# A change to a kernel

A Trainium2 kernel in raw Bass. Each change is traced through the code before it is run; then its result is given, and at the end why.

## The inputs

From the reference program:

~~~python
kernel_name = 'mk_flamingo_gated_d1_seqx_r8_662c69'
~~~

The reference program's inputs, by name, type and shape:

~~~text
x: float32 [16, 128, 256]
ctx_2048: float32 [16, 128, 256]
g_xattn: float32 [1]
g_ffn: float32 [1]
L0_xattn_Wq: float32 [256, 256]
L0_xattn_bq: float32 [256]
L0_xattn_Wkv: float32 [256, 512]
L0_xattn_bkv: float32 [512]
L0_xattn_Wp: float32 [256, 256]
L0_xattn_bp: float32 [256]
L0_ffn_router_w: float32 [32, 256]
L0_ffn_expert_bias: float32 [32]
L0_ffn_gate_w: float32 [32, 128, 256]
L0_ffn_up_w: float32 [32, 128, 256]
L0_ffn_down_w: float32 [32, 256, 128]
L0_ffn_shared_gate_w: float32 [128, 256]
L0_ffn_shared_up_w: float32 [128, 256]
L0_ffn_shared_down_w: float32 [256, 128]
~~~

## The kernel

This version passes the check below. Parts that the changes do not touch are left out, as marked.

~~~python
from contextlib import ExitStack
import numpy as np
import concourse.bass as bass
from concourse import mybir
ALU = mybir.AluOpType
ACT = mybir.ActivationFunctionType
AX = mybir.AxisListType
F32 = mybir.dt.float32
BF16 = mybir.dt.bfloat16
F16 = mybir.dt.float16
U8 = mybir.dt.uint8
U16 = mybir.dt.uint16
I32 = mybir.dt.int32
U32 = mybir.dt.uint32
P = 128
ROUND = 1.5 * 2.0 ** 23
OFFSET = 1024.0
class Stage:
    def __init__(self, sem, step=1):
        self.sem, self.step, self.count = sem, step, 0
    def mark(self, instruction):
        instruction.then_inc(self.sem, self.step)
        self.count += self.step
        return self.sem, self.count
class Engine:
    def __init__(self, eng):
        self.eng, self.seen = eng, {}
    def need(self, *steps):
        for step in steps:
            if step is None:
                continue
            sem, value = step
            if self.seen.get(id(sem), 0) < value:
                self.seen[id(sem)] = value
                self.eng.wait_ge(sem, value)
        return self.eng
def build(nc, io):
    T, D = io["x"].shape
    H, HD = 16, D // 16
    E, K = io["router_wT"].shape[1], 4
    I = io["experts"].shape[1] // (E + 1) // (3 * D // P)
    NT, C = T // P, D // P
    PAIRS = H // 2
    REGION = T + P
    NTILE = (T * K - E) // P + E
    BIG = float(2 ** 17)
    SENT = -3.0e38
    FE = 2 * C * I + D
    LN255 = float(np.log(np.float64(255.0)))
    with ExitStack() as ctx:
        scopes = [ctx]
        def sb(name, shape, dt=F32):
            return scopes[-1].enter_context(nc.sbuf_tensor(name, shape, dt))
        def open_scope():
            scopes.append(ExitStack())
        def close_scope():
            scopes.pop().close()
        def stage(name, step=1):
            return Stage(ctx.enter_context(nc.semaphore(name)), step)
        pe, dve, act, pool, sp = (Engine(e) for e in (nc.tensor, nc.vector, nc.scalar, nc.gpsimd, nc.sync))
        x_sb = sb("x_sb", [P, NT, D])
        xn = sb("xn", [P, NT, D])
        wp = sb("wp", [P, C, D])
        rows = sb("rows", [1, 3 * D + 2])
        bv = sb("bv", [P, C])
        wr = sb("wr", [P, C, E])
        eb = sb("eb", [1, E])
        bias_e = sb("bias_e", [P, E])
        x2T = sb("x2T", [P, C, T])
        before = sb("before", [P, P], BF16)
        ones_sq = sb("ones_sq", [P, P], BF16)
        region0 = sb("region0", [P, E])
        key0 = sb("key0", [P, E])
        iota_i = sb("iota_i", [P, E], I32)
        lane_i = sb("lane_i", [P, 1], I32)
        lane = sb("lane", [P, 1])
        token_i = sb("token_i", [P, NT], I32)
        token = sb("token", [P, NT])
        load = sb("load", [P, E], BF16)
        pos_i = sb("pos_i", [P, NT, K], I32)
        score_e = sb("score_e", [P, NT, E])
        keys = sb("keys", [P, NT, E])
        top_keys = sb("top_keys", [P, NT, 8])
        share = sb("share", [P, NT, K])
        ones = sb("ones", [1, P])
        ident = sb("ident", [P, P])
        ident_b = sb("ident_b", [P, P], BF16)
# ... lines 88 to 96 stand in the diff
        neg_sq = sb("neg_sq", [P, NT, H])
        open_scope()
        wq = sb("wq", [P, C, D])
        wkv = sb("wkv", [P, C, 2 * D])
        xT = sb("xT", [P, C, T])
        cT = x2T
        vT = xn[:].rearrange("p n d -> p (n d)").rearrange("p (c t) -> p c t", c=C)
        ld_x = stage("ld_x", 16)
        ld_w = stage("ld_w", 16)
        ld_c = stage("ld_c", 16)
        ld_l = stage("ld_l", 16)
        got_x = ld_x.mark(nc.sync.dma_start(x_sb[:], io["x"].rearrange("(n p) d -> p n d", p=P)))
        for src, dst in ((io["wq"], wq), (io["wkv"], wkv)):
            got_w = ld_w.mark(nc.sync.dma_start(dst[:], src.rearrange("(c p) d -> p c d", p=P)))
        got_w = ld_w.mark(nc.sync.dma_start(rows[:], io["rows"]))
        got_w = ld_w.mark(nc.sync.dma_start(bv[:], io["bv"]))
        got_c = ld_c.mark(nc.scalar.dma_start(cT[:], io["ctxT"].rearrange("(c p) t -> p c t", p=P)))
        got_l = ld_l.mark(nc.scalar.dma_start(wp[:], io["wp"].rearrange("(c p) d -> p c d", p=P)))
        got_l = ld_l.mark(nc.scalar.dma_start(wr[:], io["router_wT"].rearrange("(c p) e -> p c e", p=P)))
        got_l = ld_l.mark(nc.scalar.dma_start(eb[:], io["expert_bias"]))
        consts = stage("consts")
        made = consts.mark(nc.gpsimd.memset(ident[:], 0.0))
        pool.need(made)
        made = consts.mark(nc.gpsimd.affine_select(out=ident[:], in_=ident[:], compare_op=ALU.not_equal, fill=1.0,
                                                   base=0, pattern=[[-1, P]], channel_multiplier=1))
        pool.need(made)
        consts.mark(nc.gpsimd.tensor_copy(ident_b[:], ident[:]))
        got_const = consts.mark(nc.gpsimd.memset(ones[:], 1.0))
        consts.mark(nc.gpsimd.memset(ones_sq[:], 1.0))
        consts.mark(nc.gpsimd.memset(load[:], 0.0))
        consts.mark(nc.gpsimd.iota(iota_i[:], pattern=[[REGION, E]], base=0, channel_multiplier=0))
        consts.mark(nc.gpsimd.iota(lane_i[:], pattern=[[0, 1]], base=0, channel_multiplier=1))
        consts.mark(nc.gpsimd.iota(token_i[:], pattern=[[P, NT]], base=0, channel_multiplier=1))
        pool.need((consts.sem, consts.count))
        consts.mark(nc.gpsimd.tensor_copy(token[:], token_i[:]))
        consts.mark(nc.gpsimd.tensor_copy(region0[:], iota_i[:]))
        consts.mark(nc.gpsimd.tensor_copy(lane[:], lane_i[:]))
        pool.need((consts.sem, consts.count))
# ... lines 135 to 141 stand in the diff
        sp.need(consts_all)
        slots_clear = st_e.mark(nc.sync.dma_start(io["slots"].rearrange("(p n) o -> p (n o)", p=P),
                                                      v_corr[:].rearrange("p n d -> p (n d)").bitcast(F32)[:, 0:E * REGION // P]))
        chain = stage("chain")
        def then(instruction):
            dve.need(chain.mark(instruction))
        root_s = stage("root_s")
        def first_inverse_root(out, var, tmp, y, n):
            then(nc.vector.tensor_scalar(tmp, var, 1e-5, None, ALU.add))
            act.need((chain.sem, chain.count))
            got = root_s.mark(nc.scalar.activation(y, tmp, ACT.Sqrt))
            dve.need(got)
            then(nc.vector.reciprocal(out, y))
            then(nc.vector.tensor_tensor(out, out, tmp, ALU.mult))
            then(nc.vector.tensor_tensor(out, out, y, ALU.add))
# ... lines 157 to 163 left out
        normed = stage("normed")
        def layer_norm():
            for n in range(NT):
                ins = nc.vector.bn_stats(stats[:, n, :], x_sb[:, n, :])
            then(ins)
            for n in range(NT):
                ins = nc.vector.bn_aggr(mv[:, n, :], stats[:, n, :])
            then(ins)
            first_inverse_root(rstd[:], mv[:, :, 1], root_t[:], root_y[:], NT)
            steps = []
# ... lines 174 to 179 left out
        free = {}
        def bank(k):
            return banks[:, k, :]
        def turn(src, dst, ready):
            out = []
            for g in range(NT // 2):
                k = g % 2
                pe.need(got_const, ready[2 * g], ready[2 * g + 1], free.get(k))
                for c in range(C):
                    for n in range(2):
                        ins = nc.tensor.transpose(bank(k)[:, (2 * c + n) * P:(2 * c + n + 1) * P],
                                                  src[:, 2 * g + n, c * P:(c + 1) * P], ident[:])
                got = turned.mark(ins)
                act.need(got)
                step = turned_out.mark(nc.scalar.copy(dst[:, :, 2 * g * P:(2 * g + 2) * P],
# ... lines 195 to 201 left out
        ins = nc.tensor.matmul(bank(6)[:, 2:2 + E], ones[:], eb[:], start=True, stop=True)
# ... lines 203 to 205 left out
        free[6] = gate_step
# ... lines 207 to 222 left out
        def did(name, instruction):
            return in_setup[name].mark(instruction)
        def project(n):
            what, g = items[n]
            k = (n + 2) % SLOT_BANKS
            row, w, src, src_step = (1, wkv, cT, got_c) if what == "k" else (0, wq, xT, xT_steps[g])
            pe.need(src_step, got_w, got_const, free.get(k))
            for m in range(2):
# ... lines 231 to 233 left out
                ins = nc.tensor.matmul(o, ones[:], rows[:, row * D:(row + 1) * D], start=False, stop=True)
            projected[n] = proj.mark(ins)
        def quantise(n):
# ... lines 237 to 241 left out
            scale = 1.0 if what == "k" else 0.25
# ... lines 243 to 255 left out
        def fill_slots(n):
# ... lines 257 to 266 left out
            a = did("pool", nc.gpsimd.tensor_tensor(kfull[b], x, sk[:, b].unsqueeze(3).broadcast_to([P, 2, H, HD]), ALU.mult))
            act.need(a, q4_read.get(n - 2))
            a = did("act", nc.scalar.copy(hi, kfull[b]))
            pool.need(a)
            a = did("pool", nc.gpsimd.tensor_tensor(x, kfull[b], hi, ALU.subtract))
            act.need(a)
            a = did("act", nc.scalar.copy(mid, x))
            pool.need(a)
            cut_done[n] = did("pool", nc.gpsimd.tensor_tensor(lo, x, mid, ALU.subtract))
        whole = {}
        def turn_item(n):
            what, g = items[n]
            b = n % 2
            for m in range(2):
                k2 = 4 + m
                t0 = (2 * g + m) * P
                pe.need(cut_done[n], *free.get(k2, ()))
                tb = bank(k2).bitcast(BF16)
                for pair in range(PAIRS):
                    ins = nc.tensor.transpose(tb[:, pair * P:(pair + 1) * P],
                                              q4[:, b, m, 2 * pair:2 * pair + 2, :, :].rearrange("p h s d -> p (h s d)"),
                                              ident_b[:])
                a = turn4.mark(ins)
                q4_read[n] = a
                act.need(a)
                tb = tb.rearrange("p (c t) -> p c t", c=PAIRS)
                if what == "k":
# ... lines 294 to 312 stand in the diff
                for t in range(T // 512):
                    k = 6 + t % 2
                    pe.need(free.get(k), got_w, got_c)
                    for d in range(C):
                        ins = nc.tensor.matmul(bank(k), wkv[:, d, D + c * P:D + (c + 1) * P],
                                               cT[:, d, t * 512:(t + 1) * 512], start=(d == 0), stop=(d == C - 1))
                    act.need(vproj.mark(ins), (turned.sem, turned.count))
                    free[k] = vout.mark(nc.scalar.activation(vT[:, c, t * 512:(t + 1) * 512], bank(k), ACT.Identity,
                                                             bias=bv[:, c:c + 1]))
        def quantise_v():
            dve.need((vout.sem, vout.count))
            then(nc.vector.tensor_reduce(vmax[:], vT, AX.X, ALU.max, apply_absolute_value=True))
            then(nc.vector.tensor_scalar(sv[:], vmax[:], 1.0 / 127.0, 1e-8, ALU.mult, ALU.max))
            then(nc.vector.reciprocal(rv[:], sv[:]))
            for c in range(C):
                ins = nc.vector.tensor_scalar(vT[:, c, :], vT[:, c, :], rv[:, c:c + 1], 127.0, ALU.mult, ALU.min)
            then(ins)
            then(nc.vector.tensor_scalar(vT, vT, -127.0, ROUND, ALU.max, ALU.add))
            dve.need(zeroed)
            then(nc.vector.tensor_scalar(vTi, vT, ROUND, None, ALU.subtract))
        def turn_v(g):
            k = 6 + g % 2
            pe.need(v_round, free.get(k))
            tb = bank(k).bitcast(BF16)
            for n in range(4):
                for c in range(C):
                    ins = nc.tensor.transpose(tb[:, (2 * n + c) * P:(2 * n + c + 1) * P],
# ... lines 340 to 344 left out
        def sum_v(g):
            k = 6 + g % 2
            pe.need(free.get(k))
            for n in range(4):
                ins = nc.tensor.matmul(bank(k)[0:2, (n // 2) * D:(n // 2 + 1) * D], ones_b[:], v_int[:, 4 * g + n, :],
# ... lines 350 to 354 left out
            free[k] = (chain.sem, chain.count)
# ... lines 356 to 364 left out
        steps = layer_norm()
# ... lines 366 to 368 left out
        for n in range(len(items)):
# ... lines 370 to 372 left out
            if n == 1:
                quantise_v()
                v_round = (chain.sem, chain.count)
                for c in range(C):
                    ins = nc.vector.tensor_scalar(wp[:, c, :], wp[:, c, :], sv[:, c:c + 1], None, ALU.mult)
                then(ins)
                wp_scaled = (chain.sem, chain.count)
            if 2 <= n < 2 + NT // 4:
                turn_v(n - 2)
                if n == 1 + NT // 4:
                    pool.need((turn4.sem, turn4.count))
                    zeroed_all.append(did("pool", nc.gpsimd.memset(vTi, 0.0)))
                    pe.need((in_setup["act"].sem, in_setup["act"].count))
# ... lines 386 to 393 left out
        setup_over = [(in_setup[e].sem, in_setup[e].count) for e in ("dve", "pool", "act")]
        k_ready = q_ready = v_ready = setup_over[2]
        v_ready2 = setup_over[0]
        close_scope()
        NB = 4
        NW = 3
        words = sb("words", [P, NW, T], U16)
        pT = sb("pT", [P, NB, NT, P], F16)
# ... lines 402 to 405 left out
        nbias = sb("nbias", [P, MR])
        psums = sb("psums", [P, NT, H, 2])
        norm = sb("norm", [P, NT, H])
        pool.need(*setup_over)
        filled = consts.mark(nc.gpsimd.memset(words[:], 0x6400))
        free.clear()
        heads_out = xn
        s_mm, s_max, s_two, s_neg, s_bias, s_exp = (stage(n) for n in ("s_mm", "s_max", "s_two", "s_neg", "s_bias", "s_exp"))
        s_sc, s_pv = stage("s_sc"), stage("s_pv")
        s_turn = [stage(f"s_turn{n}", 16) for n in range(NB)]
        U = NT * H
        scored, maxd, scored2, expd, turnd, pvd, biasd, normd = ({} for _ in range(8))
        bytes_of = words[:].bitcast(U8).rearrange("p b (t two) -> p b t two", two=2)
# ... lines 419 to 425 stand in the diff
            scored[j] = s_mm.mark(score(bank(j % 2), u, m * 512))
        def do_max(u, m):
            j = 4 * u + m
            dve.need(scored[j], biasd.get(u - MR))
            maxd[j] = s_max.mark(nc.vector.tensor_reduce(hmax[:, u % MR, m:m + 1], bank(j % 2), AX.X, ALU.max))
        def do_bias(u):
            t, h = divmod(u, H)
            r = u % MR
            two = slice(r, r + 2)
            dve.need(maxd[4 * u + 7], biasd.get(u - MR))
            pool.need(s_two.mark(nc.vector.tensor_reduce(umax[:, two], hmax[:, two, :], AX.X, ALU.max)))
            pool.need(expd.get(2 * (u + 1 - MR) + 1), q_ready)
            pool.need(s_neg.mark(nc.gpsimd.tensor_tensor(nb_t[:, two], umax[:, two], neg_sq[:, t, h:h + 2], ALU.mult)))
            biasd[u] = biasd[u + 1] = s_bias.mark(nc.gpsimd.tensor_scalar(nbias[:, two], nb_t[:, two], LN255, None, ALU.add))
        def do_scores_exp(u, half):
            j = 2 * u + half
            pe.need(expd.get(j - 2), free.get(3 + 2 * (j % 2)), free.get(4 + 2 * (j % 2)))
            for m in range(2):
                ins = score(bank(3 + 2 * (j % 2) + m), u, (2 * half + m) * 512)
            scored2[j] = s_sc.mark(ins)
        def do_exp(u, half):
            t, h = divmod(u, H)
            j = 2 * u + half
            b0 = 3 + 2 * (j % 2)
            act.need(scored2[j], biasd[u], filled, turnd.get(u - NW))
            expd[j] = s_exp.mark(nc.scalar.activation(
# ... lines 452 to 457 left out
        def do_pv(u, half):
# ... lines 459 to 461 left out
            for kt in range(half * NT // 2, (half + 1) * NT // 2):
                ins = nc.tensor.matmul(bank(7)[:, cols], pT[:, u % NB, kt, :], v_int[:, kt, cols],
# ... lines 464 to 466 left out
            step = s_pv.mark(ins)
            if half == 1:
                pvd[u] = step
        by = {name: stage(f"by_{name}") for name in ("pe", "dve", "act", "pool")}
        queue = {"pe": pe, "dve": dve, "act": act, "pool": pool}
        def does(name, instruction):
            return by[name].mark(instruction)
# ... lines 474 to 488 left out
        st_xn = stage("st_xn", 16)
# ... lines 490 to 505 left out
        def pool_ops(*instructions):
            for make in instructions:
                step = does("pool", make())
# ... lines 509 to 527 left out
        def write_bank2(*instructions, last=True):
            pe.need(bank2["read"])
            for make in instructions:
                ins = make()
# ... lines 532 to 590 left out
        def choose_experts(t):
# ... lines 592 to 642 left out
            a = read_bank2("dve", lambda: nc.vector.scalar_tensor_tensor(
                out=keys[:, t, :], in0=half_b[:, 0:E], scalar=-1.0, in1=key0[:], op0=ALU.mult, op1=ALU.add))
            yield
            pool.need(a, ranked)
            a = does("pool", nc.gpsimd.tensor_tensor(keys[:, t, :], keys[:, t, :], mask_b[:], ALU.mult))
            does("pool", nc.gpsimd.tensor_tensor(load[:], load[:], mask_b[:], ALU.add))
            yield from later(2)
            dve.need(a)
            a = does("dve", nc.vector.max(top_keys[:, t, :], keys[:, t, :]))
            yield
            pool.need(a)
            pool_ops(lambda: nc.gpsimd.tensor_scalar(pos_i[:, t, :], top_keys[:, t, 0:K], -1.0, BIG, ALU.mult, ALU.add))
            yield
            pool.need(slots_clear)
            for k in range(K):
                st_x.mark(nc.gpsimd.indirect_dma_start(
                    out=io["slots"], out_offset=bass.IndirectOffsetOnAxis(ap=pos_i[:, t, k:k + 1].bitcast(U32), axis=0),
                    in_=token[:, t:t + 1], in_offset=None))
                yield from later(2)
        projecting, logit_read, logit_ready = [False], [None], {}
        def by_now(name):
            return by[name].sem, by[name].count
        x2T_ready = {}
        to_close, to_route = [], []
        def advance():
            if to_close and next(to_close[0][1], "over") == "over":
                t, _ = to_close.pop(0)
# ... lines 670 to 675 stand in the diff
            for half in range(2):
                if i < U:
                    do_scores_max(i, 2 * half)
                    do_max(i, 2 * half)
                if 0 <= a < U:
                    do_scores_exp(a, half)
                    do_exp(a, half)
                advance()
                if i < U:
                    do_scores_max(i, 2 * half + 1)
                    do_max(i, 2 * half + 1)
                if v >= 0:
                    do_pv(v, half)
                if v >= 0 and v % H == H - 1:
                    do_norm_scale(v // H) if half == 0 else do_norm(v // H)
                if half == 0:
                    advance()
            if i < U and i % 2 == 1:
# ... lines 694 to 719 stand in the diff
        le = sb("le", [P, E])
        tmp = sb("tmp", [P, E])
        tile_no = sb("tile_no", [P, 1])
# ... lines 723 to 741 stand in the diff
        then(nc.vector.tensor_copy(ends[0][:], ntile[:]))
        step, q = 1, 0
        while step < E:
            nc.vector.tensor_copy(ends[1 - q][:, 0:step], ends[q][:, 0:step])
            then(nc.vector.tensor_tensor(ends[1 - q][:, step:E], ends[q][:, step:E], ends[q][:, 0:E - step], ALU.add))
            step, q = 2 * step, 1 - q
        end = ends[q]
        then(nc.vector.tensor_scalar(s1[:, 0:1], end[:, E - 1:E], -1.0, None, ALU.add))
        then(nc.vector.tensor_scalar(tile_no[:], lane[:], s1[:, 0:1], None, ALU.min))
        then(nc.vector.tensor_scalar(le[:], end[:], tile_no[:], None, ALU.is_le))
        then(nc.vector.tensor_reduce(e_t[:], le[:], AX.X, ALU.add))
        then(nc.vector.tensor_tensor(tmp[:], le[:], end[:], ALU.mult))
        then(nc.vector.tensor_reduce(s1[:, 1:2], tmp[:], AX.X, ALU.max))
        then(nc.vector.tensor_scalar(first[:], tile_no[:], s1[:, 1:2], None, ALU.subtract))
# ... lines 756 to 782 stand in the diff
        top_k = top_keys[:, :, 0:K]
# ... lines 784 to 942 stand in the diff
            if k == K - 1:
                sp.need(acc[-1])
                st_o.mark(nc.sync.dma_start(io["out"].rearrange("(n p) d -> n p d", p=P)[t], x_sb[:, t, :]))
        sp.need((st_o.sem, st_o.count))
        close_scope()
def kernel(x, ctx_2048, g_xattn, g_ffn, L0_xattn_Wq, L0_xattn_bq, L0_xattn_Wkv, L0_xattn_bkv, L0_xattn_Wp,
           L0_xattn_bp, L0_ffn_router_w, L0_ffn_expert_bias, L0_ffn_gate_w, L0_ffn_up_w, L0_ffn_down_w,
           L0_ffn_shared_gate_w, L0_ffn_shared_up_w, L0_ffn_shared_down_w):
    import concourse.bacc as bacc
    from concourse.bass_utils import run_bass_kernel_spmd as run
# ... lines 953 to 961 stand in the diff
    experts = np.concatenate(parts + [down.transpose(2, 0, 1)], axis=2).reshape(128, -1)
    arrays = {
        "x": n(x).reshape(-1, D),
        "ctxT": n(ctx_2048).reshape(-1, D).T,
        "wq": n(L0_xattn_Wq), "wkv": n(L0_xattn_Wkv), "wp": n(L0_xattn_Wp),
        "rows": np.concatenate([n(L0_xattn_bq), bkv[:D], n(L0_xattn_bp), n(g_xattn).reshape(1),
                                n(g_ffn).reshape(1)])[None, :],
        "bv": bkv[D:].reshape(-1, 128).T,
        "router_wT": n(L0_ffn_router_w).T,
        "expert_bias": n(L0_ffn_expert_bias)[None, :],
        "experts": experts,
    }
    arrays = {k: np.ascontiguousarray(a) for k, a in arrays.items()}
    nc = bacc.Bacc("TRN2", target_bir_lowering=False, num_devices=1)
    io = {k: nc.dram_tensor(f"in_{k}", a.shape, mybir.dt.from_np(a.dtype), kind="ExternalInput").ap()
          for k, a in arrays.items()}
    T = arrays["x"].shape[0]
    io["out"] = nc.dram_tensor("out_y", (T, D), F32, kind="ExternalOutput").ap()
    E, K = arrays["router_wT"].shape[1], 4
    io["slots"] = nc.dram_tensor("slots", (E * (T + 128), 1), F32, kind="Internal").ap()
    io["x_norm"] = nc.dram_tensor("x_norm", (T, D), F32, kind="Internal").ap()
    io["y_rows"] = nc.dram_tensor("y_rows", (((T * K - E) // 128 + E) * 128, D), F32, kind="Internal").ap()
    build(nc, io)
    r = run(nc, [{f"in_{k}": a for k, a in arrays.items()}], core_ids=[0])
    return r.results[0]["out_y"].reshape(x.shape)
~~~

## The check

Each version is built for the chip and then run in the instruction-level simulator with its race detector on. The run must end, and the outputs must be finite and agree with the reference within bounds. A version can fail by a data race, a semaphore race, a deadlock, NaN or inf, wrong values, a read of memory that it has not written, or a refusal by the build. The simulator fills memory that was never written with NaN and refuses most reads of bytes that still belong to an earlier tile. The race detector takes semaphore waits and drains, with what follows from them, as order. Queue order serves between TensorE's matmuls and transposes, except in the row-tile case below; on another engine it does not order a compute instruction's write after an earlier compute instruction's read, whatever the distance. It also counts as data races, when nothing orders them, two engines on one PSUM bank and 32-partition quadrant, reads included; two matmuls from different row tiles of one tiling mode into one bank and quadrant; and two Pool instructions in which different Q7 cores both read or both write the same 16 partitions, the cores being counted from each operand's start partition. A wait on an engine's compute instruction covers its earlier compute instructions. Most reads of SBUF or PSUM bytes last written under another tensor's name are refused, padding included.

## Change 1, to the kernel above

~~~diff
--- before.py
+++ after.py
@@ -88,9 +88,13 @@
         gates = sb("gates", [P, 2])
         banks = ctx.enter_context(nc.psum_tensor("banks", [P, 8, 512], F32))
         open_scope()
-        qT = sb("qT", [P, H, T], BF16)
-        kT = sb("kT", [P, PAIRS, T], BF16)
-        v_int = sb("v_int", [P, NT, D], BF16)
+        arena = sb("arena", [P, (NT * H * P + PAIRS * T + NT * D) // 2])
+        Q_END, K_END = NT * H * P, NT * H * P + PAIRS * T
+        arena_b = arena[:].bitcast(BF16)
+        qT = arena_b[:, 0:Q_END].rearrange("p (t h q) -> p t h q", t=NT, h=H)
+        kT = arena_b[:, Q_END:K_END].rearrange("p (c t) -> p c t", c=PAIRS)
+        v_int = arena_b[:, K_END:K_END + NT * D].rearrange("p (n d) -> p n d", n=NT)
+        W = arena[:, 0:(E + 1) * FE].rearrange("p (e f) -> p e f", e=E + 1)
         v_corr = sb("v_corr", [P, NT // 2, D], F16)
         minus_offset = sb("minus_offset", [P, P], F16)
         sq = sb("sq", [P, NT, H])
@@ -135,7 +139,7 @@
         consts.mark(nc.gpsimd.tensor_scalar(key0[:], region0[:], -1.0, BIG, ALU.mult, ALU.add))
         consts.mark(nc.gpsimd.affine_select(out=before[:], in_=ones_sq[:], compare_op=ALU.is_gt, fill=0.0,
                                             base=0, pattern=[[1, P]], channel_multiplier=-1))
-        zeroed = consts.mark(nc.gpsimd.memset(qT[:], 0.0))
+        zeroed = consts.mark(nc.gpsimd.memset(arena_b[:, 0:Q_END], 0.0))
         consts.mark(nc.gpsimd.memset(v_corr[:], 0.0))
         consts_all = consts.mark(nc.gpsimd.memset(minus_offset[:], -OFFSET))
         st_e = stage("st_e", 16)
@@ -294,19 +298,19 @@
                     free[k2] = (did("act", nc.scalar.copy(kT[:, :, t0:t0 + P], tb)),)
                 elif m == 0:
                     act.need(*zeroed_all)
-                    did("act", nc.scalar.copy(qT[0:64, 0:H:2, t0:t0 + P], tb[0:64]))
-                    free[k2] = (did("act", nc.scalar.copy(qT[64:P, 1:H:2, t0:t0 + P], tb[64:P])),)
+                    did("act", nc.scalar.copy(qT[0:64, 2 * g + m, 0:H:2, :], tb[0:64]))
+                    free[k2] = (did("act", nc.scalar.copy(qT[64:P, 2 * g + m, 1:H:2, :], tb[64:P])),)
                 else:
                     act.need(*zeroed_all)
-                    x1 = did("act", nc.scalar.copy(qT[0:64, 0:H:2, t0:t0 + P], tb[0:64]))
+                    x1 = did("act", nc.scalar.copy(qT[0:64, 2 * g + m, 0:H:2, :], tb[0:64]))
                     dve.need(a, *zeroed_all)
-                    free[k2] = (x1, did("dve", nc.vector.tensor_copy(qT[64:P, 1:H:2, t0:t0 + P], tb[64:P])))
+                    free[k2] = (x1, did("dve", nc.vector.tensor_copy(qT[64:P, 2 * g + m, 1:H:2, :], tb[64:P])))
         vproj = stage("vproj")
         vout = stage("vout")
         vmax = sb("vmax", [P, C])
         sv = sb("sv", [P, C])
         rv = sb("rv", [P, C])
-        vTi = qT[:, H - 2:H, :]
+        vTi = qT[:, NT - 2:NT].rearrange("p t h q -> p t (h q)")
         ones_b = sb("ones_b", [P, 2], BF16)
         def project_v():
             for c in range(C):
@@ -419,7 +423,7 @@
         word_f16 = words[:].bitcast(F16)
         def score(out, u, k0):
             t, h = divmod(u, H)
-            return nc.tensor.matmul(out, qT[:, h, t * P:(t + 1) * P], kT[:, h // 2, k0:k0 + 512], start=True, stop=True)
+            return nc.tensor.matmul(out, qT[:, t, h, :], kT[:, h // 2, k0:k0 + 512], start=True, stop=True)
         def do_scores_max(u, m):
             j = 4 * u + m
             pe.need(*setup_over, maxd.get(j - 2), free.get(j % 2))
@@ -670,6 +674,17 @@
                 to_route.append(choose_experts(t))
             if to_route and next(to_route[0], "over") == "over":
                 to_route.pop(0)
+        ld_w2 = [stage(f"ld_w2_{n}", 16) for n in range(2)]
+        slots_got, slots_asked = [], [0]
+        def load_weights(tiles_over, steps):
+            n = slots_asked[0]
+            if n <= E and (n + 1) * FE * 4 <= tiles_over * H * P * 2:
+                ask_weights(steps)
+        def ask_weights(steps):
+            n = slots_asked[0]
+            sp.need(*steps)
+            slots_got.append(ld_w2[n % 2].mark(nc.sync.dma_start(W[:, n, :], io["experts"][:, n * FE:(n + 1) * FE])))
+            slots_asked[0] += 1
         LAG_X, LAG_V = 3, 6
         for i in range(U + LAG_V):
             a, v = i - LAG_X, i - LAG_V
@@ -694,26 +709,128 @@
                 do_bias(i - 1)
             if 0 <= a < U:
                 do_turn(a)
+                t_over = a // H
+                if t_over > 0 and a % 4 in (1, 3) and a % H > LAG_X:
+                    load_weights(t_over, (scored2[2 * t_over * H - 1], scored[4 * t_over * H - 1]))
             if v >= 0 and v % H == H - 1:
                 to_close.append((v // H, close_layer(v // H)))
             advance()
+        over = (maxd[4 * U - 1], expd[2 * U - 1], normd[NT - 1], turnd[U - 1], pvd[U - 1])
+        sp.need(*over)
+        while slots_asked[0] <= E:
+            ask_weights(over)
+        pe.need(*over)
+        dve.need(*over)
+        act.need(*over)
+        room = words[:].rearrange("p b t -> p (b t)").bitcast(F32)
+        R, NY = 4, 3
+        gu = room[:, 0:R * 2 * P].rearrange("p (r f) -> p r f", r=R)
+        th = room[:, R * 2 * P:R * 3 * P].rearrange("p (r f) -> p r f", r=R)
+        hid = room[:, R * 3 * P:R * 4 * P].rearrange("p (r f) -> p r f", r=R)
+        hidT = arena[:, (E + 1) * FE:(E + 1) * FE + R * P].rearrange("p (r f) -> p r f", r=R)
+        y_sb = room[:, R * 4 * P:R * 4 * P + NY * D].rearrange("p (r f) -> p r f", r=NY)
+        room2 = pT[:].rearrange("p b n t -> p (b n t)").bitcast(F32)
+        NX, NXT = 4, 3
+        xg = room2[:, 0:NX * D].rearrange("p (r f) -> p r f", r=NX)
+        xgT = room2[:, NX * D:(NX + NXT) * D].rearrange("p (r c t) -> p r c t", r=NXT, c=C)
+        moved = room2[:, (NX + NXT) * D:(NX + NXT) * D + NT * K * E].rearrange("p (n k e) -> p n k e", n=NT, k=K)
+        half_gate = sb("half_gate", [P, 1])
+        then(nc.vector.tensor_scalar(half_gate[:], gates[:, 1:2], 0.5, None, ALU.mult))
+        EARLY = NT - 2
+        TILES = [("shared", t) for t in range(EARLY)] + [("expert", g) for g in range(NTILE)] + \
+                [("shared", t) for t in range(EARLY, NT)]
+        ld_xg = [stage(f"ld_xg{n}", 16) for n in range(NX)]
+        st_y = [stage(f"st_y{n}", 16) for n in range(NY)]
+        names = ("t_turn", "t_copy", "t_gu", "t_clip", "t_tanh", "t_gate", "t_hid", "t_hturn", "t_hcopy", "t_down", "t_out")
+        st = {n: stage(n) for n in names}
+        done = {n: {} for n in names}
+        fetched, stored, expert_of = {}, {}, {}
+        def mark(name, j, ins):
+            done[name][j] = st[name].mark(ins)
+        def fetch(j):
+            if j < len(TILES) and TILES[j][0] == "expert":
+                g = TILES[j][1]
+                pool.need(done["t_turn"].get(j - NX), (st_xn.sem, st_xn.count), rows_step[0])
+                fetched[j] = ld_xg[g % NX].mark(nc.gpsimd.indirect_dma_start(
+                    out=xg[:, g % NX, :], out_offset=None, in_=io["x_norm"],
+                    in_offset=bass.IndirectOffsetOnAxis(ap=rows_i[:, g:g + 1].bitcast(U32), axis=0)))
+        def turn_rows(j):
+            kind, g = TILES[j]
+            if kind == "expert":
+                pe.need(fetched[j], done["t_copy"].get(j - 2))
+                for c in range(C):
+                    ins = nc.tensor.transpose(bank(j % 2)[:, c * P:(c + 1) * P], xg[:, g % NX, c * P:(c + 1) * P], ident[:])
+                mark("t_turn", j, ins)
+                act.need(done["t_turn"][j], done["t_gu"].get(j - NXT))
+                mark("t_copy", j, nc.scalar.copy(xgT[:, j % NXT].rearrange("p c t -> p (c t)"), bank(j % 2)[:, 0:D]))
+        def name_expert(j):
+            kind, g = TILES[j]
+            if kind == "shared":
+                pe.need(slots_got[0])
+                expert_of[j] = 0
+            else:
+                pe.need(slots_got[E - 1], slots_got[E], expert_step[0])
+                expert_of[j] = nc.tensor.value_load(expert_i[0:1, g:g + 1], min_val=1, max_val=E)
+        def gate_up(j):
+            kind, t = TILES[j]
+            b = (0 if j < EARLY else 2) + j % 2
+            pe.need(done["t_clip"].get(j - 2), done["t_copy"][j] if kind == "expert" else x2T_ready[t])
+            src = xgT[:, j % NXT] if kind == "expert" else x2T[:, :, t * P:(t + 1) * P]
+            for c in range(C):
+                w = W[:, bass.ds(expert_of[j], 1), c * 2 * I:(c + 1) * 2 * I].rearrange("p o f -> p (o f)")
+                ins = nc.tensor.matmul(bank(b)[:, 0:2 * I], src[:, c, :], w, start=(c == 0), stop=(c == C - 1))
+            mark("t_gu", j, ins)
+            dve.need(done["t_gu"][j], done["t_hid"].get(j - R), done["t_tanh"].get(j - R))
+            mark("t_clip", j, nc.vector.tensor_scalar(gu[:, j % R, :], bank(b)[:, 0:2 * I], 7.0, -7.0, ALU.min, ALU.max))
+            act.need(done["t_clip"][j], done["t_gate"].get(j - R))
+            mark("t_tanh", j, nc.scalar.activation(th[:, j % R, :], gu[:, j % R, 0:I], ACT.Tanh, scale=0.5))
+        def hidden(j):
+            q = j % R
+            dve.need(done["t_tanh"][j], done["t_hturn"].get(j - R))
+            mark("t_gate", j, nc.vector.scalar_tensor_tensor(out=hid[:, q, :], in0=th[:, q, :], scalar=1.0,
+                                                             in1=gu[:, q, 0:I], op0=ALU.add, op1=ALU.mult))
+            dve.need(done["t_gate"][j])
+            mark("t_hid", j, nc.vector.tensor_tensor(hid[:, q, :], hid[:, q, :], gu[:, q, I:2 * I], ALU.mult))
+        def turn_hidden(j):
+            pe.need(done["t_hid"][j], done["t_hcopy"].get(j - 2))
+            mark("t_hturn", j, nc.tensor.transpose(bank(4 + j % 2)[:, 0:P], hid[:, j % R, :], ident[:]))
+            dve.need(done["t_hturn"][j], done["t_down"].get(j - R))
+            mark("t_hcopy", j, nc.vector.tensor_copy(hidT[:, j % R, :], bank(4 + j % 2)[:, 0:P]))
+        def down(j):
+            kind, t = TILES[j]
+            o = bank(6 + j % 2)[:, 0:D]
+            pe.need(done["t_hcopy"][j], done["t_out"].get(j - 2))
+            w = W[:, bass.ds(expert_of.pop(j), 1), 2 * C * I:FE].rearrange("p o f -> p (o f)")
+            mark("t_down", j, nc.tensor.matmul(o, hidT[:, j % R, :], w, start=True, stop=True))
+            if kind == "shared":
+                dve.need(done["t_down"][j])
+                mark("t_out", j, nc.vector.scalar_tensor_tensor(out=x_sb[:, t, :], in0=o, scalar=half_gate[:],
+                                                                in1=x_sb[:, t, :], op0=ALU.mult, op1=ALU.add))
+                shared_in[t] = done["t_out"][j]
+                return
+            act.need(done["t_down"][j], stored.get(t - NY))
+            mark("t_out", j, nc.scalar.copy(y_sb[:, t % NY, :], o))
+            sp.need(done["t_out"][j])
+            stored[t] = st_y[t % NY].mark(nc.sync.dma_start(io["y_rows"][t * P:(t + 1) * P, :], y_sb[:, t % NY, :]))
+        shared_in = {}
+        LAGS = ((0, turn_rows), (5, turn_hidden), (2, gate_up), (1, name_expert), (3, hidden), (6, down))
+        def run_tiles(first, last, beside=None):
+            for i in range(first, last + 6):
+                for lag, step in LAGS:
+                    if first <= i - lag < last:
+                        step(i - lag)
+                        if lag == 0 and i + NX < last:
+                            fetch(i + NX)
+                if beside:
+                    beside()
+        rows_step, expert_step = [None], [None]
+        def advance_some():
+            for _ in range(4):
+                advance()
+        run_tiles(0, EARLY, advance_some)
         while to_close or to_route:
             advance()
-        close_scope()
-        open_scope()
-        over = (by_now("pe"), by_now("dve"), by_now("act"), by_now("pool"), expd[2 * U - 1])
-        for k in range(8):
-            free[k] = None
-        W = sb("W", [P, E + 1, FE])
-        ld_shared = stage("ld_shared", 16)
-        ld_exp = stage("ld_exp", 16)
-        sp.need(*over)
-        sp.need(turnd[U - 1], pvd[U - 1])
-        got_shared = ld_shared.mark(nc.sync.dma_start(W[:, E, :], io["experts"][:, E * FE:(E + 1) * FE]))
-        for g in range(4):
-            e0, e1 = g * E // 4, (g + 1) * E // 4
-            got_exp = ld_exp.mark(nc.sync.dma_start(W[:, e0:e1, :].rearrange("p e f -> p (e f)"),
-                                                    io["experts"][:, e0 * FE:e1 * FE]))
+        spare = v_corr[:].rearrange("p n d -> p (n d)").bitcast(F32)
         count = sb("count", [P, E])
         ntile = sb("ntile", [P, E])
         ends = [sb(f"ends{n}", [P, E]) for n in range(2)]
@@ -723,19 +840,17 @@
         e_t = sb("e_t", [P, 1])
         first = sb("first", [P, 1])
         first_i = sb("first_i", [P, 1], I32)
-        lists = sb("lists", [P, P])
+        lists = spare[:, 0:P]
         s1 = sb("s1", [P, 2])
-        spread = sb("spread", [P, P])
-        rows_i = sb("rows_i", [P, P], I32)
+        spread = spare[:, P:2 * P]
+        rows_i = spare[:, 3 * P:4 * P].bitcast(I32)
         expert_i = sb("expert_i", [1, P], I32)
-        ones_f = sb("ones_f", [P, P])
-        pe.need(*over)
-        dve.need(*over)
-        act.need(*over)
-        counted = does("pe", nc.tensor.matmul(bank(0)[:, 0:E], ones_sq[:], load[:], start=True, stop=True))
+        ones_f = spare[:, 2 * P:3 * P]
+        pe.need(by_now("pool"), done["t_clip"][EARLY - 1])
+        counted = does("pe", nc.tensor.matmul(bank(3)[:, 0:E], ones_sq[:], load[:], start=True, stop=True))
         dve.need(counted)
-        then(nc.vector.memset(ones_f[:], 1.0))
-        then(nc.vector.tensor_copy(count[:], bank(0)[:, 0:E]))
+        then(nc.vector.memset(ones_f, 1.0))
+        then(nc.vector.tensor_copy(count[:], bank(3)[:, 0:E]))
         then(nc.vector.tensor_scalar(tmp[:], count[:], float(P - 1), 1.0 / P, ALU.add, ALU.mult))
         then(nc.vector.tensor_scalar(tmp[:], tmp[:], 0.5 - 0.5 / P, ROUND, ALU.subtract, ALU.add))
         then(nc.vector.tensor_scalar(ntile[:], tmp[:], ROUND, None, ALU.subtract))
@@ -756,27 +871,29 @@
         then(nc.vector.tensor_scalar(s1[:, 0:1], e_t[:], float(REGION // P), None, ALU.mult))
         then(nc.vector.tensor_scalar(first_i[:], first[:], s1[:, 0:1], None, ALU.add))
         first_ready = (chain.sem, chain.count)
-        then(nc.vector.tensor_scalar(spread[:], ident[:], e_t[:], None, ALU.mult))
+        then(nc.vector.tensor_scalar(spread, ident[:], e_t[:], None, ALU.mult))
         ld_list = stage("ld_list", 16)
         pool.need((st_x.sem, st_x.count), first_ready)
         got_list = ld_list.mark(nc.gpsimd.indirect_dma_start(
-            out=lists[:], out_offset=None, in_=io["slots"].rearrange("(r p) o -> r (p o)", p=P),
+            out=lists, out_offset=None, in_=io["slots"].rearrange("(r p) o -> r (p o)", p=P),
             in_offset=bass.IndirectOffsetOnAxis(ap=first_i[:, 0:1].bitcast(U32), axis=0)))
         pe.need((chain.sem, chain.count))
-        a = does("pe", nc.tensor.matmul(bank(1)[:, 0:P], ones_f[:], spread[:], start=True, stop=True))
+        a = does("pe", nc.tensor.matmul(bank(3)[:, 0:P], ones_f, spread, start=True, stop=True))
         dve.need(a)
-        then(nc.vector.tensor_copy(expert_i[:], bank(1)[0:1, 0:P]))
-        expert_ready = (chain.sem, chain.count)
-        pe.need(got_list)
-        a = does("pe", nc.tensor.transpose(bank(0)[:, 0:P], lists[:], ident[:]))
+        then(nc.vector.tensor_scalar(expert_i[:], bank(3)[0:1, 0:P], 1.0, None, ALU.add))
+        expert_step[0] = (chain.sem, chain.count)
+        pe.need(got_list, expert_step[0])
+        a = does("pe", nc.tensor.transpose(bank(3)[:, 0:P], lists, ident[:]))
         dve.need(a)
-        then(nc.vector.tensor_copy(rows_i[:], bank(0)[:, 0:P]))
-        rows_ready = (chain.sem, chain.count)
+        then(nc.vector.tensor_copy(rows_i, bank(3)[:, 0:P]))
+        rows_step[0] = (chain.sem, chain.count)
+        for j in range(EARLY, EARLY + NX):
+            fetch(j)
         shift = sb("shift", [P, E])
-        pick = sb("pick", [P, NT, K, E])
-        moved = sb("moved", [P, NT, K, E])
-        weight = sb("weight", [P, NT, E])
+        pick = xn[:, 0:NT // 2, :].rearrange("p n d -> p (n d)").rearrange("p (n k e) -> p n k e", n=NT, k=K)
+        weight = xn[:, NT // 2:NT // 2 + 2, :].rearrange("p n d -> p (n d)").rearrange("p (n e) -> p n e", n=NT)
         total = sb("total", [P, NT])
+        dve.need((st_xn.sem, st_xn.count))
         y_f = sb("y_f", [P, NT, K])
         y_i = sb("y_i", [P, NT * K], I32)
         over_k = [P, NT, K, E]
@@ -784,159 +901,40 @@
         then(nc.vector.tensor_tensor(shift[:], end[:], ntile[:], ALU.subtract))
         then(nc.vector.tensor_scalar(shift[:], shift[:], float(P), None, ALU.mult))
         then(nc.vector.tensor_tensor(shift[:], shift[:], region0[:], ALU.subtract))
-        then(nc.vector.tensor_tensor(pick[:], keys[:].unsqueeze(2).broadcast_to(over_k),
+        then(nc.vector.tensor_tensor(pick, keys[:].unsqueeze(2).broadcast_to(over_k),
                                      top_k.unsqueeze(3).broadcast_to(over_k), ALU.is_equal))
-        then(nc.vector.tensor_tensor(moved[:].rearrange("p n k e -> p (n k) e"), pick[:].rearrange("p n k e -> p (n k) e"),
+        then(nc.vector.tensor_tensor(moved.rearrange("p n k e -> p (n k) e"), pick.rearrange("p n k e -> p (n k) e"),
                                      shift[:].unsqueeze(1).broadcast_to([P, NT * K, E]), ALU.mult))
-        then(nc.vector.tensor_reduce(y_f[:], moved[:], AX.X, ALU.add))
+        then(nc.vector.tensor_reduce(y_f[:], moved, AX.X, ALU.add))
         then(nc.vector.tensor_tensor(y_f[:], y_f[:], top_k, ALU.subtract))
         then(nc.vector.tensor_scalar(y_i[:], y_f[:].rearrange("p n k -> p (n k)"), BIG, None, ALU.add))
         y_ready = (chain.sem, chain.count)
         def weigh():
-            then(nc.vector.tensor_scalar(weight[:], keys[:], 0.0, None, ALU.is_gt))
-            then(nc.vector.tensor_tensor(weight[:], weight[:], score_e[:], ALU.mult))
-            then(nc.vector.tensor_reduce(total[:], weight[:], AX.X, ALU.add))
+            then(nc.vector.tensor_scalar(weight, keys[:], 0.0, None, ALU.is_gt))
+            then(nc.vector.tensor_tensor(weight, weight, score_e[:], ALU.mult))
+            then(nc.vector.tensor_reduce(total[:], weight, AX.X, ALU.add))
             then(nc.vector.tensor_scalar(total[:], total[:], 1e-20, None, ALU.add))
             then(nc.vector.reciprocal(total[:], total[:]))
             then(nc.vector.tensor_scalar(total[:], total[:], 0.5, gates[:, 1:2], ALU.mult, ALU.mult))
-            then(nc.vector.tensor_tensor(weight[:], weight[:], total[:].unsqueeze(2).broadcast_to([P, NT, E]), ALU.mult))
-            then(nc.vector.tensor_tensor(moved[:], pick[:], weight[:].unsqueeze(2).broadcast_to(over_k), ALU.mult))
-            then(nc.vector.tensor_reduce(share[:], moved[:], AX.X, ALU.add))
+            then(nc.vector.tensor_tensor(weight, weight, total[:].unsqueeze(2).broadcast_to([P, NT, E]), ALU.mult))
+            then(nc.vector.tensor_tensor(moved, pick, weight.unsqueeze(2).broadcast_to(over_k), ALU.mult))
+            then(nc.vector.tensor_reduce(share[:], moved, AX.X, ALU.add))
         weigh()
-        J = NT + NTILE
-        NX = 4
-        xg = sb("xg", [P, NX, D])
-        xgT = sb("xgT", [P, 3, C, P])
-        R = 4
-        gu = sb("gu", [P, R, 2 * I])
-        th = sb("th", [P, R, I])
-        hid = sb("hid", [P, R, I])
-        hidT = sb("hidT", [I, R, P])
-        NY = 3
-        y_sb = sb("y_sb", [P, NY, D])
-        half_gate = sb("half_gate", [P, 1])
-        then(nc.vector.tensor_scalar(half_gate[:], gates[:, 1:2], 0.5, None, ALU.mult))
-        ld_xg = [stage(f"ld_xg{n}", 16) for n in range(NX)]
-        st_y = [stage(f"st_y{n}", 16) for n in range(NY)]
-        names = ("t_turn", "t_copy", "t_gu", "t_clip", "t_tanh", "t_gate", "t_hid", "t_hturn", "t_hcopy", "t_down", "t_out")
-        st = {n: stage(n) for n in names}
-        done = {n: {} for n in names}
-        fetched, stored = {}, {}
-        pool.need((st_xn.sem, st_xn.count), rows_ready)
-        def mark(name, j, ins):
-            done[name][j] = st[name].mark(ins)
-        def fetch(j):
-            if j >= NT:
-                g = j - NT
-                pool.need(done["t_turn"].get(j - NX))
-                fetched[j] = ld_xg[g % NX].mark(nc.gpsimd.indirect_dma_start(
-                    out=xg[:, g % NX, :], out_offset=None, in_=io["x_norm"],
-                    in_offset=bass.IndirectOffsetOnAxis(ap=rows_i[:, g:g + 1].bitcast(U32), axis=0)))
-        def turn_rows(j):
-            if j >= NT:
-                pe.need(fetched[j], done["t_copy"].get(j - 2))
-                for c in range(C):
-                    ins = nc.tensor.transpose(bank(j % 2)[:, c * P:(c + 1) * P], xg[:, (j - NT) % NX, c * P:(c + 1) * P], ident[:])
-                mark("t_turn", j, ins)
-        def copy_rows(j):
-            if j >= NT:
-                act.need(done["t_turn"][j], done["t_gu"].get(j - 3))
-                mark("t_copy", j, nc.scalar.copy(xgT[:, j % 3].rearrange("p c t -> p (c t)"), bank(j % 2)[:, 0:D]))
-        def weights(j):
-            if j < NT:
-                pe.need(got_shared)
-                return E
-            pe.need(got_exp, expert_ready)
-            return nc.tensor.value_load(expert_i[0:1, j - NT:j - NT + 1], min_val=0, max_val=E - 1)
-        def gate_up(j, e):
-            pe.need(done["t_clip"].get(j - 2), done["t_copy"].get(j) if j >= NT else x2T_ready[j])
-            src = x2T[:, :, j * P:(j + 1) * P] if j < NT else xgT[:, j % 3]
-            for c in range(C):
-                w = W[:, bass.ds(e, 1), c * 2 * I:(c + 1) * 2 * I].rearrange("p o f -> p (o f)")
-                ins = nc.tensor.matmul(bank(2 + j % 2)[:, 0:2 * I], src[:, c, :], w, start=(c == 0), stop=(c == C - 1))
-            mark("t_gu", j, ins)
-        def clip(j):
-            dve.need(done["t_gu"][j], done["t_hid"].get(j - R), done["t_tanh"].get(j - R))
-            mark("t_clip", j, nc.vector.tensor_scalar(gu[:, j % R, :], bank(2 + j % 2)[:, 0:2 * I], 7.0, -7.0, ALU.min, ALU.max))
-        def tanh(j):
-            act.need(done["t_clip"][j], done["t_gate"].get(j - R))
-            mark("t_tanh", j, nc.scalar.activation(th[:, j % R, :], gu[:, j % R, 0:I], ACT.Tanh, scale=0.5))
-        def hidden(j):
-            q = j % R
-            dve.need(done["t_tanh"][j], done["t_hturn"].get(j - R))
-            mark("t_gate", j, nc.vector.scalar_tensor_tensor(out=hid[:, q, :], in0=th[:, q, :], scalar=1.0,
-                                                             in1=gu[:, q, 0:I], op0=ALU.add, op1=ALU.mult))
-            dve.need(done["t_gate"][j])
-            mark("t_hid", j, nc.vector.tensor_tensor(hid[:, q, :], hid[:, q, :], gu[:, q, I:2 * I], ALU.mult))
-        def turn_hidden(j):
-            pe.need(done["t_hid"][j], done["t_hcopy"].get(j - 2))
-            mark("t_hturn", j, nc.tensor.transpose(bank(4 + j % 2)[:, 0:P], hid[:, j % R, :], ident[:]))
-        def copy_hidden(j):
-            dve.need(done["t_hturn"][j], done["t_down"].get(j - R))
-            mark("t_hcopy", j, nc.vector.tensor_copy(hidT[:, j % R, :], bank(4 + j % 2)[:, 0:P]))
-        def down(j, e):
-            pe.need(done["t_hcopy"][j], done["t_out"].get(j - 2))
-            w = W[:, bass.ds(e, 1), 2 * C * I:FE].rearrange("p o f -> p (o f)")
-            mark("t_down", j, nc.tensor.matmul(bank(6 + j % 2)[:, 0:D], hidT[:, j % R, :], w, start=True, stop=True))
-        def finish(j):
-            q = j % 2
-            if j < NT:
-                dve.need(done["t_down"][j])
-                mark("t_out", j, nc.vector.scalar_tensor_tensor(out=x_sb[:, j, :], in0=bank(6 + q)[:, 0:D],
-                                                                scalar=half_gate[:], in1=x_sb[:, j, :],
-                                                                op0=ALU.mult, op1=ALU.add))
-                return
-            g = j - NT
-            act.need(done["t_down"][j], stored.get(j - NY))
-            mark("t_out", j, nc.scalar.copy(y_sb[:, g % NY, :], bank(6 + q)[:, 0:D]))
-            sp.need(done["t_out"][j])
-            stored[j] = st_y[g % NY].mark(nc.sync.dma_start(io["y_rows"][g * P:(g + 1) * P, :], y_sb[:, g % NY, :]))
-        experts_of = {}
-        for j in range(NT, NT + NX):
-            fetch(j)
-        LAG_C, LAG_G, LAG_H, LAG_T, LAG_D = 1, 2, 3, 5, 6
-        for i in range(J + LAG_D):
-            def due(lag):
-                return i - lag if 0 <= i - lag < J else None
-            j = due(0)
-            if j is not None:
-                turn_rows(j)
-                copy_rows(j)
-                if i + NX < J and i >= NT:
-                    fetch(i + NX)
-            j = due(LAG_T)
-            if j is not None:
-                turn_hidden(j)
-                copy_hidden(j)
-            j = due(LAG_G)
-            if j is not None:
-                gate_up(j, experts_of[j])
-                clip(j)
-                tanh(j)
-            j = due(LAG_C)
-            if j is not None:
-                experts_of[j] = weights(j)
-            j = due(LAG_H)
-            if j is not None:
-                hidden(j)
-            j = due(LAG_D)
-            if j is not None:
-                down(j, experts_of.pop(j))
-                finish(j)
+        run_tiles(EARLY, len(TILES))
         NG = 8
-        yg = moved[:].rearrange("p n k e -> p (n k e)").rearrange("p (g d) -> p g d", g=NG)
+        yg = moved.rearrange("p n k e -> p (n k e)").rearrange("p (g d) -> p g d", g=NG)
         ld_yg = [stage(f"ld_yg{n}", 16) for n in range(NG)]
         s_acc = stage("s_acc")
         st_o = stage("st_o", 16)
         acc = []
-        pool.need(y_ready, *(stored[j] for j in range(J - NY, J)))
+        pool.need(y_ready, *(stored[g] for g in range(NTILE - NY, NTILE)))
         for m in range(NT * K):
             t, k = divmod(m, K)
             pool.need(acc[m - NG] if m >= NG else None)
             got = ld_yg[m % NG].mark(nc.gpsimd.indirect_dma_start(
                 out=yg[:, m % NG, :], out_offset=None, in_=io["y_rows"],
                 in_offset=bass.IndirectOffsetOnAxis(ap=y_i[:, m:m + 1].bitcast(U32), axis=0)))
-            dve.need(got, acc[-1] if acc else None)
+            dve.need(got, acc[-1] if acc else None, shared_in[t])
             acc.append(s_acc.mark(nc.vector.scalar_tensor_tensor(out=x_sb[:, t, :], in0=yg[:, m % NG, :],
                                                                  scalar=share[:, t, k:k + 1], in1=x_sb[:, t, :],
                                                                  op0=ALU.mult, op1=ALU.add)))
@@ -953,9 +951,9 @@
     n = np.asarray
     D = x.shape[-1]
     bkv = n(L0_xattn_bkv)
-    gate = np.concatenate([n(L0_ffn_gate_w), n(L0_ffn_shared_gate_w)[None]])
-    up = np.concatenate([n(L0_ffn_up_w), n(L0_ffn_shared_up_w)[None]])
-    down = np.concatenate([n(L0_ffn_down_w), n(L0_ffn_shared_down_w)[None]])
+    gate = np.concatenate([n(L0_ffn_shared_gate_w)[None], n(L0_ffn_gate_w)])
+    up = np.concatenate([n(L0_ffn_shared_up_w)[None], n(L0_ffn_up_w)])
+    down = np.concatenate([n(L0_ffn_shared_down_w)[None], n(L0_ffn_down_w)])
     parts = []
     for c in range(D // 128):
         parts += [gate[:, :, c * 128:(c + 1) * 128].transpose(2, 0, 1), up[:, :, c * 128:(c + 1) * 128].transpose(2, 0, 1)]
~~~

### Trace

1. The diff in order.
 - qT, kT and v_int become views of one F32 `arena`, and W is a view of the same bytes.
 - The zero memset, the copies into qT, `vTi` and `score` move to layout (t, h, q).
 - `ld_w2` (two semaphores), `load_weights` and `ask_weights` stream W in during attention.
 - `over` is rebuilt. The FFN buffers move into the arena, words, pT, v_corr and xn.
 - Shared tiles 0 to EARLY-1 run beside the remaining `advance()` work.
 - Routing uses bank 3, and expert numbers gain 1.
 - The old FFN loop becomes `run_tiles`. The host puts the shared expert first.

2. Sizes. Four 512-wide scores per row give T = 2048, so NT = 16. `pick` needs 64·E elements in 8·D, and `weight` needs 16·E in 2·D. With D = 256 this gives E = 32, C = 2, PAIRS = 8, I = 128, FE = 768 and NTILE = 95. The arena holds (32768+16384+4096)/2 = 26624 floats. W takes 33·768 = 25344 and hidT ends at 25856, so both fit.

3. Other views. words has 12288 bytes = 3072 floats. gu ends at 1024, th at 1536, hid at 2048 and y_sb at 2816. pT has 4096 floats. xg ends at 1024, xgT at 1792 and moved at 3840. v_corr has 1024 floats and 512 are used. All fit, and each read goes by the owning tensor's name. The tail reuses large buffers, so the space sum does not grow dangerously.

4. Does `vTi` keep its shape? `qT[:, NT-2:NT]` folded gives [P, 2, 2048], equal to C by T. It is zeroed again through `zeroed_all`, which the qT copies wait for. The first memset covers 0:Q_END. The copy target `qT[0:64, 2*g+m, 0:H:2, :]` is [64, 8, 128], the same element count as tb. `score` reads `qT[:, t, h, :]`, [P, 128], which matches.

5. Is a weight slot loaded over live query data? The condition is (n+1)·3072 <= tiles_over·4096. tiles_over = 1 admits n = 0, 2 admits n = 1, 3 admits n = 2 and 3, and 15 admits up to n = 19. The steps are `scored2[2*t_over*H-1]` and `scored[4*t_over*H-1]`, the last readers of tile t_over-1 on PE. `t_over = a // H` means both exist when traced. SP waits for them before the DMA, so there is no overwrite. Slots from 20 on reach kT and are asked with `over`, whose expd, maxd and pvd entries cover the score and PV matmuls.

6. `turnd[U-1]` names only one of four s_turn semaphores. Are other transposes into pT or out of words still open? `pvd[U-1]` is a PE step, and each PV matmul reads a pT that its transpose filled. The exact wait in `do_pv` is left out. If it is the usual one, pvd closes all four.

7. v_corr against `slots_clear`: the DMA reads floats 0:544, and ones_f is written at 256:384. Pool waits for slots_clear before its scatter, and later pool work is counted. PE waits `by_now("pool")`, and DVE waits `counted` before the memset. Ordered.

8. Banks. Early gate_up uses 0 and 1, turn_hidden 4 and 5, down 6 and 7, and the hidden layer work is named bank2. Counting uses bank 3 after `over`. turn_rows(14) writes bank 0 after fetched[14], which waits rows_step on DVE, behind every early clip. gate_up(15) writes bank 3 after the row-list copy, again through fetched[15]. No two engines meet in banks 0 and 3 on the printed lines.

9. xn and moved. `dve.need((st_xn.sem, st_xn.count))` precedes the first write of pick. yg overlays moved while pool waits only y_ready and the last stores. The last store follows t_hcopy on DVE, issued after `weigh()` in which each step waits. That closes it. Experts: expert_i is e_t + 1, value_load is bounded 1 to 32, and the host order has shared at 0. Values agree.

10. Now the completion waits on W. `slots_got.append(ld_w2[n % 2].mark(nc.sync.dma_start(...)))` puts n = 0, 2, 4, …, 32 on ld_w2_0: values 16, 32, …, 272. n = 1, 3, …, 31 go on ld_w2_1: 16 to 256. The waits are `pe.need(slots_got[0])` at value 16, then `pe.need(slots_got[E - 1], slots_got[E], ...)` at 256 and 272.

11. The last two values are the full totals, so only all increments reach them. Is value 16 also owned by one DMA? SP issues n = 2 at tiles_over = 3 after `sp.need(*steps)`. Those steps are score matmuls of tile 2, whose own waits do not name `ld_w2_0`. No printed line waits on ld_w2_0 before n = 2 is issued. PE's first wait on it stands after all attention, in name_expert(0).

12. Does queue order help? The Trainium skill's DMA page says completion is not FIFO per issuing engine, and that two DMAs in flight sharing one semaphore let a wait pass on the later one's partial increments. It asks for one semaphore per in-flight slot. Here DMAs 0, 2, 4 and onward share `ld_w2_0`, so the question is whether >= 16 can be met by increments of n = 2 or 4 while slot 0 is incomplete. PE then reads W[:, 0] in gate_up(0).

13. Compare the other rotating semaphores. st_y reuses one only after ACT waited `stored.get(t - NY)`. ld_xg reuses after t_turn, which waited fetched, and ld_yg after acc. ld_w and ld_l are waited only at totals. The slot 0 wait alone is an intermediate value with later increments unordered.

14. Deadlock: SP waits name earlier score steps, and `over` steps need no DMA queued behind them on SP. x2T_ready(13) is asked after 60 further advances, well behind its layer. No cycle is seen.

15. Weighing. Layout, sizes and data reuse hold on printed lines. What stands out is the PE wait on `slots_got[0]` at 16 on a semaphore that sixteen further DMAs also raise. No printed line waits on `ld_w2_0` before n = 2 is issued. In simulated time the values would probably be right, so the forecast is a detector report of a semaphore race.

Verdict before the run: it fails with a semaphore race (chance of passing: 24 in 100).

### Result

The version failed with a semaphore race.

~~~text
SemaphoreRace: DVE (I-25989) increments semaphore 156:t_out from 109 to 110 and is not ordered after SP (I-25979)'s wait for it >= 109, which can be met by Activation (I-25977) (incremented it to 109) and also by this update: on hardware the wait may pass after either.
~~~

## Trying a fix

Two engines raise `t_out`: DVE in `down` for shared tiles, ACT for expert tiles. With E = 32, `TILES` has 14 shared, 95 expert and 2 shared entries, so ACT raises 108 to 109 at j = 108 and DVE 109 to 110 at j = 109. SP's wait at 109 guards the store of `y_sb`, but `down(109)` waits only for `t_out[107]`, so DVE may increment before ACT. The change set this off by placing shared tiles behind expert ones. Shared tiles need their own count, with the per-tile entries that guard banks 6 and 7 kept; an extra wait would serialise the engines. Slot 0 also gets its own semaphore, for the doubt at `slots_got[0]` (steps 10 to 12).

~~~diff
--- before.py
+++ after.py
@@ -675,5 +675,5 @@
             if to_route and next(to_route[0], "over") == "over":
                 to_route.pop(0)
-        ld_w2 = [stage(f"ld_w2_{n}", 16) for n in range(2)]
+        ld_w2 = [stage(f"ld_w2_{n}", 16) for n in range(3)]
         slots_got, slots_asked = [], [0]
         def load_weights(tiles_over, steps):
@@ -684,5 +684,5 @@
             n = slots_asked[0]
             sp.need(*steps)
-            slots_got.append(ld_w2[n % 2].mark(nc.sync.dma_start(W[:, n, :], io["experts"][:, n * FE:(n + 1) * FE])))
+            slots_got.append(ld_w2[n % 2 if n else 2].mark(nc.sync.dma_start(W[:, n, :], io["experts"][:, n * FE:(n + 1) * FE])))
             slots_asked[0] += 1
         LAG_X, LAG_V = 3, 6
@@ -742,5 +742,5 @@
         ld_xg = [stage(f"ld_xg{n}", 16) for n in range(NX)]
         st_y = [stage(f"st_y{n}", 16) for n in range(NY)]
-        names = ("t_turn", "t_copy", "t_gu", "t_clip", "t_tanh", "t_gate", "t_hid", "t_hturn", "t_hcopy", "t_down", "t_out")
+        names = ("t_turn", "t_copy", "t_gu", "t_clip", "t_tanh", "t_gate", "t_hid", "t_hturn", "t_hcopy", "t_down", "t_out", "t_sum")
         st = {n: stage(n) for n in names}
         done = {n: {} for n in names}
@@ -805,7 +805,7 @@
             if kind == "shared":
                 dve.need(done["t_down"][j])
-                mark("t_out", j, nc.vector.scalar_tensor_tensor(out=x_sb[:, t, :], in0=o, scalar=half_gate[:],
+                mark("t_sum", j, nc.vector.scalar_tensor_tensor(out=x_sb[:, t, :], in0=o, scalar=half_gate[:],
                                                                 in1=x_sb[:, t, :], op0=ALU.mult, op1=ALU.add))
-                shared_in[t] = done["t_out"][j]
+                done["t_out"][j] = shared_in[t] = done["t_sum"][j]
                 return
             act.need(done["t_down"][j], stored.get(t - NY))
~~~

`t_out` now counts 95 ACT steps and `t_sum` 16 DVE steps, so each has one raising engine. `down(j)` still waits for the tile that used its bank two tiles earlier. Slot 0 alone reaches 16 on its semaphore; the other 32 slots total 256 on each of two, the values awaited. The patch takes two more semaphores and no SBUF. The main risk is a later fault in the final gather or in the outputs, which the stopped run may have hidden. Chance of passing: 80 in 100.

The patched version passed the check.

The run confirms the separate DVE count for shared tiles; it cures that fault and adds no wait. The `ld_w2` hunk was not tested alone, so the run does not show that it was needed. The patched version was not run on a chip. In the cause, "`down(109)` waits only for `t_out[107]`" is false: it also waits for `done["t_hcopy"][j]`, which does not order Activation's copy of tile 108 either.

## Why change 1 failed

The deciding rule is the race detector's: an increment that a wait does not count must come after that wait or after the increments counted. Before the change the loop took all shared tiles first, so no DVE mark of `t_out` followed an Activation mark. A chip could meet the same fault, though no run on a chip is shown: the Trainium skill's overview says engines run in parallel and synchronize only through semaphores, so SP could store `y_sb` before Activation has copied tile 108 into it.

The trace in hindsight. The forecast reached the outcome by a wrong cause: steps 10 to 13 blamed `ld_w2`, while the message names `t_out`.

Step 13 is false: "The slot 0 wait alone is an intermediate value with later increments unordered". SP's wait on `t_out` is one. Step 15's forecast of a detector report for `slots_got[0]` is false: the failing run was past that wait, at the last expert tiles, and reported `t_out` instead. The patched version gives slot 0 its own semaphore.

Step 5 is false: "Slots from 20 on reach kT". Slot 20 ends at 64512 bytes, below 65536, and slot 21 is the first to cross.

Step 6 rested on a left-out wait.

To carry over. When two engines, or several DMAs, increment one semaphore, check for each wait on it that every increment which the wait does not count is ordered after the wait or after the increments that it counts. Where the engine goes by tile kind, as here, look first at each change of kind.
